# A change to a kernel

A Trainium2 kernel in raw Bass. Each change is traced through the code before it is run; then its result is given, and at the end why.

## The inputs

From the reference program:

~~~python
kernel_name = 'mk_xattn_ffn_d2_seqx_r4_c2a5bc'
~~~

The reference program's inputs, by name, type and shape:

~~~text
x: float32 [2, 1024, 256]
ctx_768: float32 [2, 77, 192]
mask_BxS2_bk0: bool [2, 77]
L0_xattn_ln_x_g: float32 [192]
L0_xattn_ln_x_b: float32 [192]
L0_xattn_ln_l_g: float32 [256]
L0_xattn_ln_l_b: float32 [256]
L0_xattn_qn_g: float32 [64]
L0_xattn_kn_g: float32 [64]
L0_xattn_Wq: float32 [256, 256]
L0_xattn_Wkv: float32 [512, 192]
L0_xattn_Wlkv: float32 [512, 256]
L0_xattn_Wo: float32 [256, 256]
L0_xattn_bo: float32 [256]
L0_ffn_W1: float32 [1024, 256]
L0_ffn_b1: float32 [1024]
L0_ffn_W2: float32 [256, 1024]
L0_ffn_b2: float32 [256]
L0_ffn_scale: float32 []
L1_xattn_Wq: float32 [256, 512]
L1_xattn_Wk: float32 [192, 512]
L1_xattn_Wv: float32 [192, 512]
L1_xattn_Wo: float32 [512, 256]
L1_xattn_bo: float32 [256]
L1_ffn_router_w: float32 [8, 256]
L1_ffn_w1: float32 [8, 256, 1024]
L1_ffn_b1: float32 [8, 1024]
L1_ffn_w2: float32 [8, 1024, 256]
L1_ffn_b2: float32 [8, 256]
~~~

## The kernel

This version passes the check below. Parts that the changes do not touch are left out, as marked.

~~~python
from contextlib import ExitStack
import concourse.bass as bass
from concourse import mybir
F32 = mybir.dt.float32
F32R = mybir.dt.float32r
BF16 = mybir.dt.bfloat16
I32 = mybir.dt.int32
U32 = mybir.dt.uint32
U8 = mybir.dt.uint8
ALU = mybir.AluOpType
ACT = mybir.ActivationFunctionType
AX = mybir.AxisListType
B, S, D, DC, SC = 2, 1024, 256, 192, 77
NT = B * S // 128
H0, DH = 4, 64
NK = 1104
# ... lines 17 to 21 left out
SIZE = {F32: 4, F32R: 4, I32: 4, U32: 4, BF16: 2, U8: 1}
HEADS = [(b, h) for b in range(B) for h in range(H0)]
COLS = [(0, 128), (128, 128), (258, 128), (386, 128), (256, 2)]
ROUTE = [(0, 4), (4, 4), (8, 4), (12, 2), (14, 2)]
# ... lines 26 to 32 stand in the diff
    owed = [0.0] * len(sides)
    for _ in main:
        for i, (side, per) in enumerate(sides):
            owed[i] += per
            while owed[i] >= 1.0:
                owed[i] -= 1.0
                next(side, None)
# ... lines 40 to 44 left out
def spaced(*streams):
    for s_ in streams:
        yield from s_
        yield
# ... lines 49 to 51 left out
def idle(n):
    for _ in range(n):
        yield
# ... lines 55 to 59 left out
def build(nc, A, out, y_dram):
    with ExitStack() as root:
        def sem(name):
            return root.enter_context(nc.semaphore(name))
        ps = root.enter_context(nc.psum_tensor("ps", [128, 8, 512], F32))
        bank = [ps[:, i, :] for i in range(8)]
        base = (nc.sbuf_base + 63) // 64 * 64
        class Arena:
            def __init__(self, at):
                self.at = at
            def __call__(self, name, shape, dt=F32):
                n = 1
                for d in shape[1:]:
                    n *= d
                size = (n * SIZE[dt] + 31) // 32 * 32
                t = nc.alloc_sbuf_tensor_at(name, shape, dt, offset=self.at)
                self.at += size
                assert self.at <= nc.sbuf_usable_end, (name, self.at)
                return t
# ... lines 79 to 98 left out
        RP = Arena(R0.at)
        wqk = [RP(f"wqk{i}", [128, 2, 512], F32R)[:, :, :] for i in range(2)]
        wv = [RP(f"wv{i}", [128, 2, 256], F32R)[:, :, :] for i in range(2)]
        wc = RP("wc", [128, 2, 512])
        ctx0 = RP("ctx0", [SC, B, DC])
        lxg = RP("lxg", [128, 2])
        lxb = RP("lxb", [128, 2])
        ctxT = RP("ctxT", [128, 2, SC + 1])
        qkr = RP("qkr", [128, 4, 256])
        qkn = RP("qkn", [128, 8, 2, 2, DH])
        kcn = RP("kcn", [SC, H0 + 1, DH])
        sq = RP("sq", [128, 2, 512])
        csq = RP("csq", [SC, 256])
# ... lines 112 to 118 stand in the diff
        QA = RA("QA", [128, H0, S], F32R)
        QB = RA("QB", [65, H0, S], F32R)
        KA = RA("KA", [128, H0, NK], F32R)
        KB = RA("KB", [65, H0, NK], F32R)
        VA = [RA(f"VA{i}", [128, 9, H0, 65]) for i in range(2)]
        gg = RA("gg", [128, 3])
        mrow = RA("mrow", [128, B, 80], U8)
        mcol8 = RA("mcol8", [SC, B], U8)
        mcol = RA("mcol", [SC, B])
        mx = RA("mx", [128, 2, 8])
        mxp = RA("mxp", [128, 8, 2])
        mrt = [[RA(f"mrt{i}{j}", [4, 128], F32R) for j in range(2)] for i in range(2)]
        PT = [RA(f"PT{i}", [128, 512]) for i in range(4)]
        ot_at = RA.at
        OT = [RA(f"OT{j}", [65, S], F32R) for j in range(2)]
        wo_in = Arena(ot_at)("wo_in", [65, H0, 258])[:, :, :]
# ... lines 135 to 137 left out
        wqk_in = [PT[2][:, :].rearrange("p (k n) -> p k n", k=2),
# ... lines 139 to 210 left out
        wh2 = [[a(f"wh2{i}{k}", [128, 2048], F32R) for k in range(2)] for i, a in enumerate((s4, Arena(base)))]
# ... lines 212 to 217 left out
        assert s4.at <= sc_at
        def normed_tile(r, i):
            return yr[:, i, :] if r < 3 else yr2[:, 2 * (r - 3) + i, :]
        def turned(r, k, i):
# ... lines 222 to 227 stand in the diff
        d_ln = sem("d_ln")
        d_wqk = sem("d_wqk")
        d_wv = sem("d_wv")
        d_ctx = sem("d_ctx")
        d_gg = sem("d_gg")
        d_rows = sem("d_rows")
# ... lines 234 to 251 left out
        g_wlo = sem("g_wlo")
        g_wo = sem("g_wo")
        g_rq = sem("g_rq")
        g_rc = sem("g_rc")
# ... lines 256 to 269 left out
        p_ht = sem("p_ht")
# ... lines 271 to 293 left out
        v_st = sem("v_st")
# ... lines 295 to 299 left out
        v_mc = sem("v_mc")
        v_qkn = sem("v_qkn")
        v_kcn = sem("v_kcn")
        v_qb = sem("v_qb")
        v_ka = sem("v_ka")
        v_kx = sem("v_kx")
        v_init = sem("v_init")
# ... lines 307 to 338 left out
        a_whi = sem("a_whi")
# ... lines 340 to 346 left out
        a_qa = sem("a_qa")
        a_ka = sem("a_ka")
# ... lines 349 to 371 left out
        def tensor_program(pe):
            busy = [None] * 8
            at = {"unit": 0}
            def side(n):
                return (3, 7 if at["unit"] < 9 else 6)[n % 2]
            def clear(b):
                if busy[b]:
                    pe.wait_ge(*busy[b])
                    busy[b] = None
            def warm(m, n):
                clear(m)
                for _ in range(n):
                    pe.transpose(bank[m][:, 0:128], ident[:, :], ident[:, :])
# ... lines 385 to 398 left out
            def ln(b, pick):
                for g in (2 * b, 2 * b + 1):
                    yield from idle(5)
                    pe.wait_ge(v_z, g + 1)
                    yield from transposed(yb[g % 2], g, pick, lambda k: (a_tsp, 2 * g + k + 1))
# ... lines 404 to 417 left out
            def ctx(b, pick):
                yield from idle(2)
                m = pick(0)
                ctx_turned(b, m)
                yield
                ctx_product(b, m, m)
                yield
                yield
# ... lines 426 to 431 left out
            def project(b, p, j, m):
                w = slice(256 * p, 256 * p + 256)
                clear(m)
# ... lines 435 to 442 stand in the diff
                if b == 0 and j == 0:
                    pe.wait_ge(a_whi, 2)
                    pe.wait_ge(g_wlo, 2)
                two_tiles(b, j, m, wv[0], wv[1]).then_inc(p_v, 1)
                busy[m] = (a_v, 4 * b + j + 1)
            def proj(b, p, pick, with_v):
                n = 0
                for j in range(4):
                    m = pick(n)
                    n += 1
                    project(b, p, j, m)
                    busy[m] = (a_sq, 4 * (2 * b + p) + j + 1)
                    yield
                    yield
                    if with_v:
                        values(b, j, pick(n))
                        n += 1
                        yield
                        yield
                    if j % 2:
                        yield
            def turn_head(h, gi, m):
                for t in range(4):
                    op = pe.transpose(bank[m][:, 128 * t:128 * t + 128],
                                      qkn[:, 4 * gi + t, h % 2, :, :].rearrange("p a d -> p (a d)"), ident[:, :])
                op.then_inc(p_ht, 1)
            def turn_ctx(h, m):
                pe.transpose(bank[m][:, 0:SC], kcn[:, h:h + 2, :].rearrange("p h d -> p (h d)"), ident[0:SC, 0:SC]).then_inc(p_kc, 1)
# ... lines 471 to 492 stand in the diff
                if qt == 0:
                    pe.wait_ge(v_ka, 2 * hi + 2)
                if qt == 4:
                    pe.wait_ge(v_qb, 2 * hi + 2)
                for j in (2, 0, 1):
                    clear(j)
                    op = pe.matmul(ps[:, j, 0:368], QA[:, h, 128 * qt:128 * qt + 128], KA[:, h, 368 * j:368 * j + 368],
                                   start=True, stop=True)
                    busy[j] = (v_mx if j < 2 else v_m3, 8 * hi + qt + 1)
                    if j == 2:
                        op.then_inc(p_m3, 1)
                op.then_inc(p_mx, 1)
            def max_row(hi, hf):
# ... lines 506 to 508 left out
                busy[0] = (a_mrt, 2 * hi + hf + 1)
            def wo_tile(hi, qt):
                h, m = hi % H0, 2 if hi < 7 else LAST_WO[qt]
                c = slice(128 * qt, 128 * qt + 128)
                clear(m)
# ... lines 514 to 521 stand in the diff
                b, h = HEADS[hi]
                units = [(hf, kt) for hf in range(2) for kt in range(9)]
                def pv(u):
                    hf, kt = units[u]
# ... lines 526 to 538 left out
                for u, (hf, kt) in enumerate(units):
# ... lines 540 to 544 left out
                    if u == 0:
                        pe.wait_ge(v_ka, 2 * hi + 2)
# ... lines 547 to 553 left out
                    pe.matmul(bank[m][0:K, :], KB[:, h, ks], QB[:, h, qc], start=False, stop=True).then_inc(p_s, 1)
# ... lines 555 to 759 left out
            def route_pick(r, turn, lb, rb):
# ... lines 761 to 790 left out
                if r >= 2:
# ... lines 792 to 797 left out
                    busy[rb] = (a_scT, r - 1)
                yield
            pe.wait_ge(g_init, 2)
            def first_row():
                clear(0)
                pe.wait_ge(v_mr, 1)
                for t in range(4):
                    op = pe.matmul(bank[0][0:65, 128 * t:128 * t + 128], mx[:, 0, t:t + 1].to_broadcast([128, 65]), ident[:, :],
                                   start=True, stop=True)
                op.then_inc(p_mT, 1)
                busy[0] = (a_mrt, 1)
# ... lines 809 to 814 stand in the diff
            for j in range(4):
                project(0, 0, j, 2 + j)
                if j == 2:
# ... lines 818 to 821 left out
            busy[0] = (v_kcn, 1)
# ... lines 823 to 826 left out
            busy[1] = (a_vc, 2)
            pe.wait_ge(v_qkn, 2)
            pe.wait_ge(a_raw, 4)
# ... lines 830 to 837 stand in the diff
                if qt < 3:
# ... lines 839 to 845 stand in the diff
            for hi in range(8):
                merge(attention(hi), (beside[hi], SIDE_RATE[hi]))
                drain(beside[hi])
# ... lines 849 to 1021 left out
        def vector_program(v):
            made = {"st": 0, "unit": 0}
            def step(op):
                op.then_inc(v_st, 1)
                made["st"] += 1
            def settle():
                v.wait_ge(v_st, made["st"])
            def norm(k, src, n0, n, P=128, twice=False):
# ... lines 1030 to 1041 left out
                v.tensor_scalar(rs[0:P, n0:n0 + n], mv[0:P, n0:n0 + n, 1], scale, eps, ALU.mult, ALU.add).then_inc(v_var, 1)
# ... lines 1043 to 1048 left out
            def centred_x(g):
                v.wait_ge(g_rstd, NORM["ln", g])
# ... lines 1051 to 1056 left out
            def halves_x(g, k, src):
# ... lines 1058 to 1061 left out
                v.tensor_tensor(lo, src[:, :], f(hi), ALU.subtract).then_inc(v_xt, 1)
            def ln(b):
                for g in (2 * b, 2 * b + 1):
                    yield from moments_x(g)
                    if g == 2:
                        v.wait_ge(p_cT, 1)
                    if g == 3:
                        v.wait_ge(p_xt, 4)
                    yield from centred_x(g)
                    for k in range(2):
                        if g == 2 and k == 0:
                            v.wait_ge(p_qk, 8)
                        halves_x(g, k, tsp[k])
                        yield
            def ctx_norm(b):
                v.wait_ge(d_ctx, 16)
                yield from norm(("ctx", b), lambda i: ctx0[:, b, :], 4 * b, 1, P=SC)
            def ctx_centred(b):
                v.wait_ge(g_rstd, NORM["ctx", b])
                v.wait_ge(p_xt, 6 if b else 2)
                v.tensor_scalar(yb[0][0:SC, 0, 0:DC], ctx0[:, b, :], mv[0:SC, 4 * b, 0:1], rs[0:SC, 4 * b:4 * b + 1],
                                ALU.subtract, ALU.mult).then_inc(v_cz, 1)
            def ctx_squares(b):
                v.wait_ge(a_vc, 2 * b + 1)
                step(v.tensor_reduce(ssc[:, 0, :], csq[:, :].rearrange("p (h d) -> p h d", h=H0), AX.X, ALU.add))
# ... lines 1087 to 1093 stand in the diff
                v.tensor_tensor(kcn[:, 0:H0, :], bank[m][0:SC, 0:256].rearrange("p (h d) -> p h d", h=H0),
                                ssc[:, 2, :].unsqueeze(2).to_broadcast([SC, H0, DH]), ALU.mult).then_inc(v_kcn, 1)
            def ctx(b, m):
                yield from ctx_norm(b)
                ctx_centred(b)
                yield
                yield
                ctx_squares(b)
                yield
                ctx_keys(b, m)
                yield
            def squares(q, src):
# ... lines 1106 to 1109 left out
                v.tensor_scalar(ssq[:, 1, c], ssq[:, 0, c], 1.0 / DH, 1e-16, ALU.mult, ALU.max).then_inc(v_ms, 1)
# ... lines 1111 to 1114 left out
            def of_head(row, t0, n, h):
                return ssq[:, row, 4 * t0:4 * t0 + 4 * n].rearrange("p (t j) -> p t j", j=4)[:, :, 2 * h:2 * h + 2]
            def mean_square(t0, n, h, src):
                sums, means = (of_head(row, t0, n, h) for row in range(2))
                step(v.tensor_reduce(sums, src, AX.X, ALU.add))
                settle()
                return v.tensor_scalar(means, sums, 1.0 / DH, 1e-16, ALU.mult, ALU.max)
            def first_squares(q):
                v.wait_ge(a_sq, q + 1)
                src = sq[:, q // 2, 256 * (q % 2):256 * (q % 2) + 256]
                mean_square(2 * q, 2, 0, src.rearrange("p (t j d) -> p t j d", t=2, j=2)).then_inc(v_ms, 1)
            def first_normalised(q):
                v.wait_ge(g_rq, q + 1)
# ... lines 1128 to 1141 stand in the diff
                for j in range(4):
                    squares(4 * P + j, sq[:, j % 2, :])
                    yield
                    yield
                    if with_v:
                        yield
                        yield
                    if j % 2:
                        v.wait_ge(g_rq, 4 * P + j + 1)
                        if j == 1:
# ... lines 1152 to 1190 stand in the diff
                    v.wait_ge(v_mr, 2 * (hi - 1) + qt // 4 + 1)
                v.wait_ge(p_m3, 8 * hi + qt + 1)
                v.tensor_reduce(mxp[:, qt, 1:2], ps[:, 2:3, 0:368], AX.XY, ALU.max).then_inc(v_m3, 1)
                v.wait_ge(p_mx, 8 * hi + qt + 1)
                v.tensor_reduce(mxp[:, qt, 0:1], ps[:, 0:2, 0:368], AX.XY, ALU.max).then_inc(v_mx, 1)
                if qt % 4 == 3:
                    v.wait_ge(v_mx, 8 * hi + qt + 1)
                    v.wait_ge(v_m3, 8 * hi + qt + 1)
                    if hi >= 2:
                        v.wait_ge(p_mT, 2 * (hi - 2) + qt // 4 + 1)
                    v.tensor_reduce(mx[:, hi % 2, qt - 3:qt + 1], mxp[:, qt - 3:qt + 1, :], AX.X, ALU.max).then_inc(v_mr, 1)
            def wo_tile(hi, qt):
                b, m = hi // H0, 2 if hi < 7 else LAST_WO[qt]
                v.wait_ge(p_wo, 8 * hi + qt + 1)
# ... lines 1205 to 1207 left out
                v.scalar_tensor_tensor(xs, bank[m][:, 0:256], rec[:, qt:qt + 1], xs, ALU.mult, ALU.add).then_inc(v_x, 1)
            def attention(hi):
                def ot(hf):
                    qc = slice(512 * hf, 512 * hf + 512)
                    v.wait_ge(a_ot, 2 * hi + hf + 1)
                    v.tensor_tensor(OT[1][:, qc], bank[6 + hf][0:65, :], f(OT[0][:, qc]), ALU.subtract).then_inc(v_ot, 1)
# ... lines 1214 to 1227 left out
            def side(n):
                return (3, 7 if made["unit"] < 9 else 6)[n % 2]
            def lnf_norm(g):
# ... lines 1231 to 1242 left out
                if g % 2 == 0:
# ... lines 1244 to 1247 left out
                    v.tensor_tensor(yl, yb[0][0:17, 0, :], f(yh), ALU.subtract).then_inc(v_lr, 1)
# ... lines 1249 to 1256 left out
            def lower(call, k, half_, m):
                hi, lo = (xt[j][:, k, 512 * half_:512 * half_ + 512] for j in range(2))
                v.wait_ge(a_xt, 2 * (call - 4) + k + 1)
                v.tensor_tensor(lo, bank[m], f(hi), ALU.subtract).then_inc(v_xt, 1)
            def w1_lora(b, pick):
                for n in range(4):
# ... lines 1263 to 1272 left out
                    v.scalar_tensor_tensor(tsp[1 - n % 2][:, :], bank[pick(n)], scl[:, 0:1], w1[:, k, 512 * a:512 * a + 512],
                                           ALU.mult, ALU.add).then_inc(v_we, 1)
# ... lines 1275 to 1396 left out
            def attention1(g):
# ... lines 1398 to 1405 left out
                for t in range(4):
# ... lines 1407 to 1411 left out
                    v.tensor_tensor(PT1[n % 2][1][:, :, :], src, f(PT1[n % 2][0][:, :, :]), ALU.subtract).then_inc(v_pT, 1)
# ... lines 1413 to 1436 left out
            def route_pick(r, lb):
# ... lines 1438 to 1446 left out
                v.tensor_tensor(ls, lv, wide, ALU.subtract).then_inc(v_lg, 1)
# ... lines 1448 to 1453 left out
                v.tensor_tensor(s4_, ls, wide, ALU.mult).then_inc(v_sc, 1)
                v.wait_ge(v_sc, r + 1)
                v.tensor_copy(rep[:, t0 % 8:t0 % 8 + n, :, t0 // 8, :],
                              s4_.unsqueeze(2).to_broadcast([128, n, 8, NE])).then_inc(v_rep, 1)
# ... lines 1458 to 1485 left out
            v.tensor_scalar(mrow[:, :, 0:SC], mrow[:, :, 0:SC], 0, None, ALU.is_equal)
            v.memset(mrow[:, :, SC:80], 1)
            v.memset(kc[:, :], 0.0)
            v.memset(kcn[:, H0, :], 0.0).then_inc(v_init, 1)
# ... lines 1490 to 1492 left out
            first_normalised(1).then_inc(v_qkn, 1)
            first_squares(3)
            first_normalised(2)
# ... lines 1496 to 1514 stand in the diff
                drain(beside[hi])
            two = lambda n: n % 2
            sd, wl, ln_ = last_wo(), both(idle(4), w2_lora(0, ((3, 4), (0, 1)))), both(idle(6), lnf_norm(2))
# ... lines 1518 to 1552 left out
            for n in range(10):
# ... lines 1554 to 1558 left out
                if n < 7:
# ... lines 1560 to 1562 left out
                    v.scalar_tensor_tensor(C_, total, float(1 << (27 - 3 * n)), Q_, ALU.mult, ALU.add).then_inc(v_rnd, 1)
# ... lines 1564 to 1582 left out
            v.tensor_scalar(mk[:, 0, 0:16], ident[:, 0:16], C_.bitcast(F32), None, ALU.mult).then_inc(v_sel, 1)
# ... lines 1584 to 1598 left out
            v.tensor_scalar(posf, posf, 1.0, None, ALU.subtract).then_inc(v_sel, 1)
# ... lines 1600 to 1614 left out
            def index(ex, after=7):
# ... lines 1616 to 1619 left out
                for b in range(B):
# ... lines 1621 to 1623 left out
                    v.tensor_tensor(oh[b][:, :, :], slots[:, :].unsqueeze(1).to_broadcast([128, 8, 128]),
                                    place[:, ts, ex].unsqueeze(2).to_broadcast([128, 8, 128]), ALU.is_equal).then_inc(v_oh, 1)
# ... lines 1626 to 1636 left out
            def gathered(ex):
                gT = GT[ex % 2]
                for n in range(4):
# ... lines 1640 to 1643 left out
                    v.tensor_tensor(gT[1][:, k, cs], bank[2 + k][:, 0:w_], f(gT[0][:, k, cs]), ALU.subtract).then_inc(v_gT, 1)
                    yield
            def rows_out(ex, banks):
# ... lines 1647 to 1649 left out
                for n, (b_, ss_) in enumerate(banks):
                    v.wait_ge(p_yT, 3 * ex + {6: 1, 7: 2, 0: 3}[b_])
                    for i, s in enumerate(ss_):
                        M = COLS[s][1]
                        v.tensor_scalar(ye[ex % 2][0:M, s, :], bank[b_][0:M, 256 * i:256 * i + 256], gate[0:M, ex, s:s + 1], None,
                                        ALU.mult).then_inc(v_ye, 1)
# ... lines 1656 to 1659 left out
            for ex in range(NE):
                side_ = both(gathered(ex + 1) if ex + 1 < NE else idle(0), index(ex + 2) if ex + 2 < NE else idle(0))
                for m in range(8):
# ... lines 1663 to 1670 left out
                    v.tensor_tensor(he[1][:, m, :], het[m % 2][:, :], f(he[0][:, m, :]), ALU.subtract).then_inc(v_he, 1)
                    next(second, None)
                for n_ in range(4):
                    next(side_, None)
                    next(side_, None)
                    if n_ == 0 and ex + 1 < NE:
                        v.wait_ge(a_wh, 2 + 6 * ex + 1)
                        v.tensor_tensor(wh1[1][:, 0:1024], wr[0][:, 0:1024], f(wh1[0][:, 0:1024]), ALU.subtract).then_inc(v_wh, 1)
# ... lines 1679 to 1683 left out
                if ex + 1 < NE:
                    w2n, c = wh2[(ex + 1) % 2], slice(1024, 2048)
                    v.wait_ge(a_wh, 2 + 6 * ex + 6)
                    v.tensor_tensor(w2n[1][:, c], wr[1][:, c], f(w2n[0][:, c]), ALU.subtract).then_inc(v_wh, 1)
            rows_out(NE - 1, ((0, (2, 3)),))
        def scalar_program(a):
            made = {"unit": 0}
            def side(n):
                return (3, 7 if made["unit"] < 9 else 6)[n % 2]
            def copy(dst, src, scale=1.0):
                return a.activation(dst, src, ACT.Copy, scale=scale)
            def ln(b, pick):
                for g in (2 * b, 2 * b + 1):
                    yield from idle(5)
                    for k in range(2):
                        a.wait_ge(p_xt, 2 * g + k + 1)
                        if g:
                            a.wait_ge(v_xt, 2 * (g - 1) + k + 1)
                        a.activation(tsp[k][:, :], bank[pick(k)], ACT.Identity, bias=lnb[:, k:k + 1],
                                     scale=lng[:, k:k + 1]).then_inc(a_tsp, 1)
                        yield
# ... lines 1705 to 1714 left out
            def ctx_squares(b, m):
                a.wait_ge(p_kv, 4 if b else 1)
                if b:
                    a.wait_ge(v_mc, 1)
                a.activation(csq[:, :], bank[m][0:SC, 0:256], ACT.Square).then_inc(a_vc, 1)
            def ctx_values(b, m):
                a.wait_ge(p_kv, 2 * b + 2)
                copy(VA[b][0:SC, 8, :, 0:64], bank[m][0:SC, 256:512].rearrange("p (h d) -> p h d", h=H0)).then_inc(a_vc, 1)
            def ctx(b, m):
                yield from idle(2)
                ctx_turned(b, m)
                yield
                ctx_squares(b, m)
                ctx_values(b, m)
                yield
                yield
            def values(b, j, m):
                a.wait_ge(p_v, 4 * b + j + 1)
                copy(VA[b][:, 2 * j:2 * j + 2, :, 0:64],
                     bank[m].rearrange("p (t h d) -> p t h d", t=2, h=H0)).then_inc(a_v, 1)
            def proj(b, p, pick, with_v):
                P, n = 2 * b + p, 0
                for j in range(4):
                    m = pick(n)
                    n += 1
                    q = 4 * P + j
                    a.wait_ge(p_qk, q + 1)
                    if P == 1 and j == 0:
                        a.wait_ge(v_init, 2)
                    if j % 2 == 0:
                        a.wait_ge(v_qkn, 2 * P + j // 2)
                    copy(qkr[:, 2 * (j % 2):2 * (j % 2) + 2, :].rearrange("p t n -> p (t n)"), bank[m])
                    a.wait_ge(v_ms, q - 1)
                    a.activation(sq[:, j % 2, :], bank[m], ACT.Square).then_inc(a_sq, 1)
                    yield
                    yield
                    if with_v:
                        values(b, j, pick(n))
                        n += 1
                        yield
# ... lines 1755 to 1768 stand in the diff
                copy(KB[0:64, h, c], f(KA[0:64, h, c])).then_inc(a_kb, 1)
            def high_ctx(H):
                h = H % H0
# ... lines 1772 to 1790 stand in the diff
            def max_row(hi, hf):
                i = hi % 2
                a.wait_ge(p_mT, 2 * hi + hf + 1)
                if hi >= 2 and rows_sent(hi - 2, hf):
                    a.wait_ge(d_mrow[2 * i + hf], 16 * rows_sent(hi - 2, hf))
                copy(mrt[i][hf][:, :], ps[0:4, 0, 0:128], -1.0).then_inc(a_mrt, 1)
            def attention(hi):
                b = hi // H0
                def ot(hf):
                    qc = slice(512 * hf, 512 * hf + 512)
                    a.wait_ge(p_pv, 18 * hi + 9 * hf + 9)
# ... lines 1802 to 1808 stand in the diff
                    n, K = 18 * hi + u, 128 if u % 9 < 8 else SC
                    a.wait_ge(p_s, n + 1)
                    if n == 0:
                        a.wait_ge(v_xt, 4)
                        a.wait_ge(g_wlo, 2)
# ... lines 1814 to 1828 left out
            def upper(call, k, half_, m):
                a.wait_ge(p_xt, 2 * call + k + 1)
                copy(xt[0][:, k, 512 * half_:512 * half_ + 512], bank[m]).then_inc(a_xt, 1)
# ... lines 1832 to 1840 left out
            def w1_lora(b):
                for n in range(4):
# ... lines 1843 to 1846 left out
                    copy(w1e[0][:, k, c], tsp[1 - n % 2][:, :]).then_inc(a_we, 1)
                    yield
            def w2_lora(b):
                for k in range(2):
                    yield
                    for r in (1, 3):
# ... lines 1853 to 1856 left out
                        copy(w2e[0][:, kt - 2:kt + 1:2, :], tsp[r // 2][:, :].rearrange("p (r n) -> p r n", r=2)).then_inc(a_w2e, 1)
                        yield
            def ffn1(g, banks):
                H = hT[g % 2]
                for m in range(8):
# ... lines 1862 to 1870 left out
                    if m % 4 != 1:
                        a.wait_ge(a_g, 8 * g + m + 1)
                        copy(H[0][:, m, :], htmp[m % 3][:, :]).then_inc(a_hT, 1)
                    yield
            def keys_values(pick):
                yield from idle(6)
                a.wait_ge(g_hT, 16)
                for n in range(8):
                    b, k, c = n // 4, n // 2 % 2, slice(308 * (n % 2), 308 * (n % 2) + 308)
                    a.wait_ge(p_wk, n + 1)
                    copy(WK[0][:, b, k, c], bank[pick(n)][:, 0:308]).then_inc(a_wk, 1)
# ... lines 1882 to 1910 left out
            def exps(n):
                a.wait_ge(v_sub, n + 1)
                a.activation(Pb[n % 3][:, 0:616], Pb[n % 3][:, 0:616], ACT.Exp, scale=DH ** -0.5).then_inc(a_exp, 1)
            def attention1(g):
# ... lines 1915 to 1920 left out
                for t in range(4):
# ... lines 1922 to 1926 left out
                    copy(PT1[n % 2][0][:, :, :], src).then_inc(a_pT, 1)
# ... lines 1928 to 1947 left out
            def route_pick(r, turn, rb):
                t0, n = ROUTE[r]
                if r < 3:
                    for k in range(2):
# ... lines 1952 to 1954 left out
                        copy(xf[:, k, :], bank[turn[k % len(turn)]]).then_inc(a_xf, 1)
# ... lines 1956 to 1967 left out
                if r >= 2:
                    c = 128 * (t0 - 8)
                    a.wait_ge(p_repT, r - 1)
                    copy(scT[:, c:c + 128 * n], bank[rb][:, 0:128 * n]).then_inc(a_scT, 1)
                yield
            def halved(dst, src, landed):
                a.wait_ge(*landed)
                copy(dst, src).then_inc(a_whi, 1)
            def first_squares(q):
# ... lines 1977 to 1980 left out
                copy(qkr[:, q, :].rearrange("p (t n) -> p t n", t=2), src[:, :, 128:256]).then_inc(a_raw, 1)
            def second_squares():
                a.wait_ge(a_raw, 4)
                a.wait_ge(v_ms, 4)
                a.activation(sq[:, :, :].rearrange("p a n -> p (a n)"), qkr[:, :, :].rearrange("p a n -> p (a n)"),
                             ACT.Square).then_inc(a_raw, 1)
            halved(wqk[0][:, :, 0:256], wqk_in[0], (d_wqk, 16))
# ... lines 1988 to 1992 left out
            halved(wv[0], wv_in, (d_wv, 16))
            for q in range(3):
                first_squares(q)
            ctx_turned(0, 0)
# ... lines 1997 to 2024 stand in the diff
                drain(beside[hi])
            two = lambda n: n % 2
            sd = both(idle(5), w2_lora(0))
# ... lines 2028 to 2053 left out
            def gathered(ex):
                for n in range(4):
# ... lines 2056 to 2060 left out
                    copy(GT[ex % 2][0][:, k, 258 * c:258 * c + w_], bank[2 + k][:, 0:w_]).then_inc(a_gT, 1)
# ... lines 2062 to 2064 left out
            for j, w_ in enumerate((wh1, wh2[0])):
                a.wait_ge(d_we[j], 16)
                copy(w_[0][:, :], wr[j][:, :]).then_inc(a_wh, 1)
            drain(gathered(0))
            for ex in range(NE):
                side_ = gathered(ex + 1) if ex + 1 < NE else idle(0)
                for m in range(8):
# ... lines 2072 to 2080 left out
                    if m % 4 != 3:
# ... lines 2082 to 2084 left out
                        copy(he[0][:, m, :], het[m % 2][:, :]).then_inc(a_he, 1)
                for s in range(4):
                    next(side_, None)
                    next(side_, None)
                    if ex + 1 < NE and s < 3:
# ... lines 2090 to 2097 left out
                        for i in range(2):
                            if s == 0:
                                c = slice(1024 * i, 1024 * i + 1024)
                                copy(wh1[0][:, c], wr[0][:, c]).then_inc(a_wh, 1)
                            else:
                                c = slice(1024 * (s - 1) + 512 * i, 1024 * (s - 1) + 512 * i + 512)
                                copy(w2n[:, c], wr[1][:, c]).then_inc(a_wh, 1)
# ... lines 2105 to 2113 left out
        def gpsimd_program(g_):
            made = {"st": 0}
            def step(op):
                op.then_inc(g_st, 1)
                made["st"] += 1
            def settle():
                g_.wait_ge(g_st, made["st"])
# ... lines 2121 to 2123 left out
            def add_row(g):
                g_.tensor_tensor(x[:, 4 * g:4 * g + 4, :], x[:, 4 * g:4 * g + 4, :],
                                 row2[:, :].unsqueeze(1).to_broadcast([128, 4, D]), ALU.add).then_inc(g_row, 1)
            def proj(P):
                for j in range(4):
                    c = slice(8 * j, 8 * j + 8)
                    g_.wait_ge(v_ms, 4 * P + j + 1)
                    g_.tensor_tensor(ssq[:, 2, c], ssq[:, 1, c], half[:, 0:8], ALU.pow).then_inc(g_rq, 1)
            def roots_of_head(t0, n, h):
                out_, in_ = (ssq[:, row, 4 * t0:4 * t0 + 4 * n].rearrange("p (t j) -> p t j", j=4)[:, :, 2 * h:2 * h + 2]
                             for row in (2, 1))
                return g_.tensor_tensor(out_, in_, half[:, 0:2 * n].rearrange("p (t j) -> p t j", j=2), ALU.pow)
            def low(dst, src, high, n):
# ... lines 2137 to 2143 stand in the diff
                    factors(("lnf", g), 4 * g, 4)
                g_.wait_ge(v_z, 4 + g + 1)
                add_row(g)
            def w1_lora(b):
                for n in range(4):
                    k, c = n // 2, slice(512 * (n % 2), 512 * (n % 2) + 512)
                    g_.wait_ge(a_we, 4 * b + n + 1)
                    g_.tensor_tensor(w1e[1][:, k, c], tsp[1 - n % 2][:, :], f(w1e[0][:, k, c]), ALU.subtract).then_inc(g_w1e, 1)
            def w2_lora(b):
                for k in range(2):
                    yield
                    for r in (1, 3):
                        w_ = slice(2 * r + k - 2, 2 * r + k + 1, 2)
                        g_.wait_ge(a_w2e, 4 * b + 2 * k + r // 2 + 1)
                        g_.tensor_tensor(w2e[1][:, w_, :], tsp[r // 2][:, :].rearrange("p (r n) -> p r n", r=2), f(w2e[0][:, w_, :]),
                                         ALU.subtract).then_inc(g_w2e, 1)
                        yield
            def ffn1(g):
                H = hT[g % 2]
                for m in range(8):
                    if m % 2:
# ... lines 2165 to 2168 left out
                        g_.tensor_tensor(H[1][:, m, :], htmp[m % 3][:, :], f(H[0][:, m, :]), ALU.subtract).then_inc(g_hT, 1)
                    yield
            def both_factors(k, n0, n):
                factors(k, n0, n)
                g_.wait_ge(g_rstd, NORM[k])
                g_.tensor_tensor(nmr[:, n0:n0 + n], nmr[:, n0:n0 + n], rs[:, n0:n0 + n], ALU.mult).then_inc(g_nmr, 1)
# ... lines 2175 to 2177 left out
            def normed(n):
                pbh = Pb[n % 3][:, 0:616].rearrange("p (h s) -> p h s", h=H1)
                g_.wait_ge(v_rec, n + 1)
                g_.tensor_tensor(pbh, pbh, sm[:, n % 3, 2, :].unsqueeze(2).to_broadcast([128, H1, SC]), ALU.mult).then_inc(g_pb, 1)
# ... lines 2182 to 2264 left out
            low(wqk[1][:, :, 0:256], wqk_in[0], wqk[0][:, :, 0:256], 1)
            factors(("ctx", 0), 0, 1, SC)
            low(wv[1], wv_in, wv[0], 2)
            step(g_.memset(wo_in[:, :, 256:258], 0.0))
            settle()
            step(g_.memset(wo_in[64:65, 1:H0, 0:256], 0.0))
            settle()
            g_.memset(wo_in[64:65, :, 256:257], 1.0).then_inc(g_wo, 1)
            g_.wait_ge(g_wo, 1)
            for q in range(4):
# ... lines 2275 to 2284 stand in the diff
            factors(("ctx", 1), 4, 1, SC)
            root_c(1)
            proj(2)
            proj(3)
            g_.wait_ge(d_rows, 64)
# ... lines 2290 to 2293 left out
            g_.wait_ge(p_ht, 16)
# ... lines 2295 to 2364 left out
            for ex in range(NE):
                if ex + 1 < NE:
                    c = slice(1024, 2048)
                    g_.wait_ge(a_wh, 2 + 6 * ex + 2)
                    g_.tensor_tensor(wh1[1][:, c], wr[0][:, c], f(wh1[0][:, c]), ALU.subtract).then_inc(g_wh, 1)
# ... lines 2370 to 2372 left out
                if ex + 1 < NE:
                    w2n = wh2[(ex + 1) % 2]
                    for i in range(2):
                        c = slice(512 * i, 512 * i + 512)
                        g_.wait_ge(a_wh, 2 + 6 * ex + 2 + i + 1)
                        g_.tensor_tensor(w2n[1][:, c], wr[1][:, c], f(w2n[0][:, c]), ALU.subtract).then_inc(g_wh, 1)
# ... lines 2379 to 2498 left out
    I = {k: np.asarray(v) for k, v in inputs.items()}
# ... lines 2500 to 2509 left out
        "wqk": np.stack([tiled(np.concatenate([W[:, c + d:c + d + 64] for d in (0, 64) for W in (Wlkv[:256].T, I["L0_xattn_Wq"].T)],
                                              axis=1)) for c in (0, 128)]),
# ... lines 2512 to 2542 left out
~~~

## The check

Each version is built for the chip and then run in the instruction-level simulator with its race detector on. The run must end, and the outputs must be finite and agree with the reference within bounds. A version can fail by a data race, a semaphore race, a deadlock, NaN or inf, wrong values, a read of memory that it has not written, or a refusal by the build. The simulator fills memory that was never written with NaN and refuses most reads of bytes that still belong to an earlier tile. The race detector takes semaphore waits and drains, with what follows from them, as order. Queue order serves between TensorE's matmuls and transposes, except in the row-tile case below; on another engine it does not order a compute instruction's write after an earlier compute instruction's read, whatever the distance. It also counts as data races, when nothing orders them, two engines on one PSUM bank and 32-partition quadrant, reads included; two matmuls from different row tiles of one tiling mode into one bank and quadrant; and two Pool instructions in which different Q7 cores both read or both write the same 16 partitions, the cores being counted from each operand's start partition. A wait on an engine's compute instruction covers its earlier compute instructions. Most reads of SBUF or PSUM bytes last written under another tensor's name are refused, padding included.

## Change 1, to the kernel above

~~~diff
--- before.py
+++ after.py
@@ -26,7 +26,7 @@
 LEAVE = (0, 1, 4, 2, 3)
 MAX_AT = (6, 7, 9, 10, 12, 13, 15, 16)
 LAST_WO = (0, 1, 2, 0, 1, 0, 1, 2)
-SIDE_RATE = (1.5, 1.4, 1.4, 1.0, 1.0, 1.0, 1.0, 1.0)
+SIDE_RATE = (1.8, 1.4, 1.4, 1.0, 1.0, 1.0, 1.0, 1.0)
 def f(ap):
     return ap.bitcast(F32)
 def merge(main, *sides):
@@ -112,7 +112,8 @@
         ssq = RP("ssq", [128, 3, 32])
         ssc = RP("ssc", [SC, 3, H0])
         kc = RP("kc", [128, 82])
-        RA = Arena(RP.at + 8960)
+        kfirst = RP("kfirst", [64, 1])
+        RA = Arena(RP.at + 8928)
         wo_at = RA.at
         wo = [RA(f"wo{i}", [65, H0, 258], F32R)[:, :, :] for i in range(2)]
         qa_at = RA.at
@@ -222,6 +223,7 @@
             return xf[:, k, 128 * i:128 * i + 128] if r < 3 else xf2[:, k, 256 * (r - 3) + 128 * i:256 * (r - 3) + 128 * i + 128]
         def turns(r):
             return 2 * r + 2 if r < 3 else r + 4
+        at_bank = {}
         yd = y_dram.rearrange("(t p) d -> p t d", p=128)
         od = out.rearrange("(t p) d -> p t d", p=128)
         d_x = [sem(f"d_x{g}") for g in range(4)]
@@ -435,8 +437,8 @@
                 if j % 2 == 0:
                     pe.wait_ge(v_xt, 2 * (2 * b + j // 2) + 2)
                 if b == 0 and j == 0:
-                    pe.wait_ge(a_whi, 2 * p + 1)
-                    pe.wait_ge(g_wlo, 2 * p + 1)
+                    pe.wait_ge(a_whi, 3 * p + 1)
+                    pe.wait_ge(g_wlo, 3 * p + 1)
                 two_tiles(b, j, m, wqk[0][:, :, w], wqk[1][:, :, w]).then_inc(p_qk, 1)
             def values(b, j, m):
                 clear(m)
@@ -471,22 +473,23 @@
             def head(b, h, pick):
                 H = 4 * b + h
                 for gi in range(2):
-                    m = pick(2 * gi)
+                    m = at_bank["head", H, gi] = pick(2 * gi)
                     clear(m)
                     if H == 1:
                         pe.wait_ge(v_init, 2)
                     else:
                         pe.wait_ge(v_qkn, 2 * (H // 2) + gi + 1)
                     turn_head(h, gi, m)
-                    busy[m] = (v_qb, 2 * H + 2) if gi else (v_kx, H + 1)
+                    busy[m] = (v_qb, 2 * H + gi + 1)
                     yield
                     if gi == 0:
-                        m = pick(1)
+                        m = at_bank["ctx", H] = pick(1)
                         clear(m)
                         pe.wait_ge(v_kcn, b + 1)
                         turn_ctx(h, m)
                         busy[m] = (v_kx, H + 1)
-                        yield
+                    yield
+                    yield
                     yield
             def max_tile(hi, qt):
                 h = hi % H0
@@ -514,8 +517,8 @@
                 if qt % 4 == 0:
                     pe.wait_ge(v_ot, 2 * hi + qt // 4 + 1)
                 if hi == 0 and qt == 0:
-                    pe.wait_ge(a_whi, 4)
-                    pe.wait_ge(g_wlo, 4)
+                    pe.wait_ge(a_whi, 3)
+                    pe.wait_ge(g_wlo, 3)
                 three(bank[m][:, 0:258], [((OT[0][:, c], OT[1][:, c]), (wo[0][:, h, :], wo[1][:, h, :]))]).then_inc(p_wo, 1)
                 busy[m] = (v_x, 8 * hi + qt + 1)
             def attention(hi):
@@ -809,6 +812,8 @@
             two = lambda n: n % 2
             warm(7, 40)
             for g in range(2):
+                if g:
+                    warm(5, 12)
                 pe.wait_ge(v_z, g + 1)
                 drain(transposed(yb[g], g, lambda k: (0, 1, 6, 7)[2 * g + k], lambda k: (a_tsp, 2 * g + k + 1)))
             warm(5, 16)
@@ -830,8 +835,9 @@
             turn_head(0, 1, 3)
             pe.wait_ge(v_kcn, 1)
             turn_ctx(0, 5)
+            at_bank["head", 0, 0], at_bank["head", 0, 1], at_bank["ctx", 0] = 6, 3, 5
             busy[5], busy[6], busy[3] = (v_kx, 1), (v_qb, 1), (v_qb, 2)
-            values(0, 0, 2)
+            values(0, 0, 4)
             pe.wait_ge(a_qa, 1)
             for qt in range(4):
                 max_tile(0, qt)
@@ -839,7 +845,7 @@
                     values(0, qt + 1, (7, 6, 7)[qt])
             first_row()
             pe.wait_ge(v_qb, 1)
-            beside = [spaced(idle(2), head(0, 1, side), proj(0, 1, side, False), head(0, 2, side)), spaced(head(0, 3, side), ln(1, side), ctx(1, side)),
+            beside = [spaced(idle(3), head(0, 1, side), proj(0, 1, side, False), head(0, 2, side)), spaced(head(0, 3, side), ln(1, side), ctx(1, side)),
                       spaced(proj(1, 0, side, True), head(1, 0, side)), spaced(head(1, 1, side)),
                       spaced(proj(1, 1, side, False), head(1, 2, side)), spaced(head(1, 3, side)),
                       spaced(lnf(0, side), lnf(1, side)), spaced(w1_lora(0, side))]
@@ -1087,7 +1093,7 @@
                 settle()
                 v.tensor_scalar(ssc[:, 1, :], ssc[:, 0, :], 1.0 / DH, 1e-16, ALU.mult, ALU.max).then_inc(v_mc, 1)
             def ctx_keys(b, m):
-                v.wait_ge(g_rc, 2 * b + 1)
+                v.wait_ge(g_rc, 3 * b + 1)
                 v.wait_ge(a_vc, 2 * b + 2 if b else 1)
                 if b:
                     v.wait_ge(p_kc, 4)
@@ -1128,14 +1134,17 @@
                 return v.tensor_tensor(qkn[:, 2 * q:2 * q + 2, 0, :, :],
                                        bank[2 + q].rearrange("p (t j d) -> p t j d", t=2, j=4)[:, :, 0:2, :],
                                        of_head(2, 2 * q, 2, 0).unsqueeze(3).to_broadcast([128, 2, 2, DH]), ALU.mult)
-            def second_squares():
+            def second_squares(i):
                 v.wait_ge(a_raw, 5)
-                mean_square(0, 8, 1, sq[:, :, :].rearrange("p a (t j d) -> p (a t) j d", t=4, j=2)).then_inc(v_mc, 1)
+                mean_square(4 * i, 4, 1, sq[:, i, :].rearrange("p (t j d) -> p t j d", t=4, j=2)).then_inc(v_mc, 1)
             def second_normalised():
-                v.wait_ge(g_rc, 2)
-                v.tensor_tensor(qkn[:, :, 1, :, :], qkr[:, :, :].rearrange("p a (t j d) -> p (a t) j d", t=2, j=2),
-                                of_head(2, 0, 8, 1).unsqueeze(3).to_broadcast([128, 8, 2, DH]), ALU.mult).then_inc(v_init, 1)
-                yield
+                for i in range(2):
+                    v.wait_ge(g_rc, 2 + i)
+                    op = v.tensor_tensor(qkn[:, 4 * i:4 * i + 4, 1, :, :],
+                                         qkr[:, 2 * i:2 * i + 2, :].rearrange("p a (t j d) -> p (a t) j d", t=2, j=2),
+                                         of_head(2, 4 * i, 4, 1).unsqueeze(3).to_broadcast([128, 4, 2, DH]), ALU.mult)
+                    yield
+                op.then_inc(v_init, 1)
                 yield
             def proj(b, p, with_v):
                 P = 2 * b + p
@@ -1152,39 +1161,45 @@
                             v.wait_ge(p_ht, 4 * P)
                         normalised(2 * j - 2, 4, qkr[:, :, :].rearrange("p t n -> p (t n)")).then_inc(v_qkn, 1)
                         yield
-            def low_q(H, gi, m):
+            def low_q(H, gi):
                 h, c = H % H0, slice(512 * gi, 512 * gi + 512)
                 v.wait_ge(a_qa, 2 * H + gi + 1)
-                v.tensor_tensor(QB[0:64, h, c], bank[m][64:128, :], f(QA[64:128, h, c]), ALU.subtract).then_inc(v_qb, 1)
-            def low_k(H, gi, m):
+                v.tensor_tensor(QB[0:64, h, c], bank[at_bank["head", H, gi]][64:128, :], f(QA[64:128, h, c]),
+                                ALU.subtract).then_inc(v_qb, 1)
+            def low_k(H, gi):
                 h, c = H % H0, slice(512 * gi, 512 * gi + 512)
                 v.wait_ge(a_ka, 2 * H + gi + 1)
-                return v.scalar_tensor_tensor(KA[64:128, h, c], bank[m][0:64, :], gg[0:64, 2:3], f(KA[0:64, h, c]),
-                                              ALU.mult, ALU.subtract)
-            def ctx_kept(H, m, first):
+                return v.scalar_tensor_tensor(KA[64:128, h, c], bank[at_bank["head", H, gi]][0:64, :], gg[0:64, 2:3],
+                                              f(KA[0:64, h, c]), ALU.mult, ALU.subtract)
+            def first_key(H):
+                v.wait_ge(p_ht, 2 * H + 1)
+                step(v.tensor_copy(kfirst[:, :], bank[at_bank["head", H, 0]][0:64, 0:1]))
+            def ctx_kept(H):
                 v.wait_ge(p_kc, H + 1)
-                step(v.tensor_copy(kc[0:64, 0:SC], bank[m][0:64, 0:SC]))
-                settle()
-                v.copy_predicated(kc[0:64, 0:80], mrow[0:64, H // H0, :],
-                                  bank[first][0:64, 0:1].to_broadcast([64, 80])).then_inc(v_kx, 1)
+                step(v.tensor_copy(kc[0:64, 0:SC], bank[at_bank["ctx", H]][0:64, 0:SC]))
+                settle()
+                v.copy_predicated(kc[0:64, 0:80], mrow[0:64, H // H0, :], kfirst[:, 0:1].to_broadcast([64, 80])).then_inc(v_kx, 1)
             def low_ctx(H):
                 h = H % H0
                 v.wait_ge(a_kc, H + 1)
                 return v.scalar_tensor_tensor(KA[64:128, h, 1024:1104], kc[0:64, 0:80], gg[0:64, 2:3],
                                               f(KA[0:64, h, 1024:1104]), ALU.mult, ALU.subtract)
-            def head(b, h, pick):
+            def head(b, h):
                 H = 4 * b + h
-                first = pick(0)
-                low_k(H, 0, first).then_inc(v_ka, 1)
-                yield
-                low_q(H, 0, first)
-                yield
-                ctx_kept(H, pick(1), first)
+                yield
+                first_key(H)
+                low_k(H, 0).then_inc(v_ka, 1)
+                yield
+                low_q(H, 0)
+                yield
+                ctx_kept(H)
                 yield
                 low_ctx(H)
-                low_k(H, 1, pick(2)).then_inc(v_ka, 1)
-                yield
-                low_q(H, 1, pick(2))
+                yield
+                low_k(H, 1).then_inc(v_ka, 1)
+                yield
+                low_q(H, 1)
+                yield
                 yield
             def max_tile(hi, qt):
                 if qt % 4 == 0 and hi:
@@ -1496,19 +1511,22 @@
             ctx_squares(0)
             first_normalised(3).then_inc(v_qkn, 1)
             ctx_keys(0, 0)
-            low_k(0, 0, 6).then_inc(v_ka, 1)
-            ctx_kept(0, 5, 6)
-            low_k(0, 1, 3)
+            first_key(0)
+            low_k(0, 0).then_inc(v_ka, 1)
+            ctx_kept(0)
+            low_k(0, 1)
             low_ctx(0).then_inc(v_ka, 1)
             max_tile(0, 0)
-            low_q(0, 0, 6)
-            for qt in range(1, 4):
-                max_tile(0, qt)
-            low_q(0, 1, 3)
-            second_squares()
-            beside = [spaced(second_normalised(), head(0, 1, side), proj(0, 1, False), head(0, 2, side)), spaced(head(0, 3, side), ln(1), ctx(1, 3)),
-                      spaced(proj(1, 0, True), head(1, 0, side)), spaced(head(1, 1, side)),
-                      spaced(proj(1, 1, False), head(1, 2, side)), spaced(head(1, 3, side)),
+            low_q(0, 0)
+            max_tile(0, 1)
+            second_squares(0)
+            max_tile(0, 2)
+            second_squares(1)
+            max_tile(0, 3)
+            low_q(0, 1)
+            beside = [spaced(second_normalised(), head(0, 1), proj(0, 1, False), head(0, 2)), spaced(head(0, 3), ln(1), ctx(1, 3)),
+                      spaced(proj(1, 0, True), head(1, 0)), spaced(head(1, 1)),
+                      spaced(proj(1, 1, False), head(1, 2)), spaced(head(1, 3)),
                       spaced(lnf(0, side), lnf(1, side)), spaced(w1_lora(0, side))]
             for hi in range(8):
                 merge(attention(hi), (beside[hi], SIDE_RATE[hi]))
@@ -1755,14 +1773,15 @@
                         yield
                     if j % 2:
                         yield
-            def high_q(H, gi, m):
-                h, c = H % H0, slice(512 * gi, 512 * gi + 512)
+            def high_q(H, gi, half_):
+                h, c, m = H % H0, slice(512 * gi, 512 * gi + 512), at_bank["head", H, gi]
                 a.wait_ge(p_ht, 2 * H + gi + 1)
-                copy(QA[64:128, h, c], bank[m][64:128, :])
-                copy(QA[0:64, h, c], bank[m][64:128, :]).then_inc(a_qa, 1)
-            def high_k(H, gi, m):
+                op = copy(QA[64 - 64 * half_:128 - 64 * half_, h, c], bank[m][64:128, :])
+                if half_:
+                    op.then_inc(a_qa, 1)
+            def high_k(H, gi):
                 a.wait_ge(p_ht, 2 * H + gi + 1)
-                copy(KA[0:64, H % H0, 512 * gi:512 * gi + 512], bank[m][0:64, :], gg[0:64, 2:3]).then_inc(a_ka, 1)
+                copy(KA[0:64, H % H0, 512 * gi:512 * gi + 512], bank[at_bank["head", H, gi]][0:64, :], gg[0:64, 2:3]).then_inc(a_ka, 1)
             def again_k(H, gi):
                 h, c = H % H0, slice(512 * gi, 512 * gi + 512)
                 a.wait_ge(a_ka, 2 * H + gi + 1)
@@ -1772,19 +1791,24 @@
                 a.wait_ge(v_kx, H + 1)
                 copy(KA[0:64, h, 1024:1104], kc[0:64, 0:80], gg[0:64, 2:3])
                 copy(KB[0:64, h, 1024:1104], kc[0:64, 0:80], gg[0:64, 2:3]).then_inc(a_kc, 1)
-            def head(b, h, pick):
+            def head(b, h):
                 H = 4 * b + h
                 if b:
                     a.wait_ge(p_pv, 18 * (h + 1))
-                high_k(H, 0, pick(0))
-                high_q(H, 0, pick(0))
+                high_k(H, 0)
+                yield
+                high_q(H, 0, 0)
+                yield
+                high_q(H, 0, 1)
                 yield
                 again_k(H, 0)
                 yield
                 high_ctx(H)
                 yield
-                high_k(H, 1, pick(2))
-                high_q(H, 1, pick(2))
+                high_k(H, 1)
+                high_q(H, 1, 0)
+                yield
+                high_q(H, 1, 1)
                 yield
                 again_k(H, 1)
                 yield
@@ -1802,7 +1826,7 @@
                     if hi:
                         a.wait_ge(p_wo, 8 * (hi - 1) + 4 * hf + 4)
                     elif hf == 0:
-                        a.wait_ge(g_wlo, 4)
+                        a.wait_ge(g_wlo, 3)
                     copy(OT[0][:, qc], bank[6 + hf][0:65, :]).then_inc(a_ot, 1)
                 for u in range(18):
                     made["unit"] = u
@@ -1997,28 +2021,30 @@
             first_squares(3)
             ctx_squares(0, 0)
             a.wait_ge(v_init, 1)
-            high_k(0, 0, 6)
-            high_q(0, 0, 6)
-            high_k(0, 1, 3)
+            high_k(0, 0)
+            high_q(0, 0, 0)
+            high_q(0, 0, 1)
+            high_k(0, 1)
             high_ctx(0)
             ctx_values(0, 1)
-            high_q(0, 1, 3)
+            values(0, 0, 4)
+            high_q(0, 1, 0)
+            high_q(0, 1, 1)
             again_k(0, 0)
-            values(0, 0, 2)
+            second_squares()
+            values(0, 1, 7)
             again_k(0, 1)
-            values(0, 1, 7)
-            second_squares()
+            a.wait_ge(g_wo, 1)
+            halved(wo[0], wo_in, (d_rows, 64))
+            values(0, 2, 6)
             halved(wqk[0][:, :, 256:512], wqk_in[1], (d_f, 16))
-            values(0, 2, 6)
             values(0, 3, 7)
             a.wait_ge(p_mT, 1)
             copy(QB[64:65, 0, 0:512], bank[0][64:65, :], -1.0).then_inc(a_mrt, 1)
-            a.wait_ge(g_wo, 1)
-            halved(wo[0], wo_in, (d_rows, 64))
-            beside = [spaced(idle(2), head(0, 1, side), proj(0, 1, side, False), head(0, 2, side)),
-                      spaced(head(0, 3, side), ln(1, side), ctx(1, 3)),
-                      spaced(proj(1, 0, side, True), head(1, 0, side)), spaced(head(1, 1, side)),
-                      spaced(proj(1, 1, side, False), head(1, 2, side)), spaced(head(1, 3, side)),
+            beside = [spaced(idle(3), head(0, 1), proj(0, 1, side, False), head(0, 2)),
+                      spaced(head(0, 3), ln(1, side), ctx(1, 3)),
+                      spaced(proj(1, 0, side, True), head(1, 0)), spaced(head(1, 1)),
+                      spaced(proj(1, 1, side, False), head(1, 2)), spaced(head(1, 3)),
                       spaced(lnf(0, side), lnf(1, side)), spaced(w1_lora(0))]
             for hi in range(8):
                 merge(attention(hi), (beside[hi], SIDE_RATE[hi]))
@@ -2137,7 +2163,7 @@
                 g_.wait_ge(a_whi, n)
                 g_.tensor_tensor(dst, src, f(high), ALU.subtract).then_inc(g_wlo, 1)
             def root_c(b):
-                g_.wait_ge(v_mc, 2 * b + 1)
+                g_.wait_ge(v_mc, 3 * b + 1)
                 g_.tensor_tensor(ssc[:, 2, :], ssc[:, 1, :], half[0:SC, 0:4], ALU.pow).then_inc(g_rc, 1)
             def lnf(g):
                 if g != 2:
@@ -2275,10 +2301,11 @@
                 g_.wait_ge(v_ms, q + 1)
                 roots_of_head(2 * q, 2, 0).then_inc(g_rq, 1)
             root_c(0)
-            low(wqk[1][:, :, 256:512], wqk_in[1], wqk[0][:, :, 256:512], 3)
-            g_.wait_ge(v_mc, 2)
-            roots_of_head(0, 8, 1).then_inc(g_rc, 1)
-            low(wo[1], wo_in, wo[0], 4)
+            low(wo[1], wo_in, wo[0], 3)
+            for i in range(2):
+                g_.wait_ge(v_mc, 2 + i)
+                roots_of_head(4 * i, 4, 1).then_inc(g_rc, 1)
+            low(wqk[1][:, :, 256:512], wqk_in[1], wqk[0][:, :, 256:512], 4)
             proj(1)
             for g in (2, 3):
                 factors(("ln", g), 4 * g, 4)
~~~

### Trace

1. Hunks in order.
- `SIDE_RATE[0]` 1.5→1.8: interleave of `beside[0]` only.
- `kfirst` [64,1] added (32 B); `RA` gap 8960→8928, so `RA` starts at the same byte.
- `at_bank` dict: PE's bank choices, read by the other programs.
- `project`: waits `a_whi`, `g_wlo` at `3*p+1`.
- PE `head`: records banks, `busy[m] = (v_qb, 2*H+gi+1)`, more yields.
- `wo_tile`: waits 4→3.
- `warm(5, 12)` added; `values(0,0,·)` bank 2→4; `idle(3)`.
- `ctx_keys` `g_rc` `3*b+1`; `second_squares`, `second_normalised` split in halves.
- DVE `first_key` (new read of a head bank), `ctx_kept` uses `kfirst`; `head` and prologue reordered.
- ACT `high_q` split; `ot` waits `g_wlo` 3; prologue reordered, `halved(wo[0])` ahead of `wqk` half 2.
- Pool: `root_c` `3*b+1`; `low(wo)` third, roots in two halves, `low(wqk)` fourth.

2. `a_whi`/`g_wlo`. ACT order: wqk first half 1, wv 2, wo 3, wqk second half 4 (if lines 1988–1992 add none; the old constants 3 and 4 agree). Pool `low` calls: 1, 2, 3 (wo), 4 (wqk). `project` p=1 waits 4, `wo_tile` waits 3, `ot` (OT aliases `wo_in`) waits `g_wlo` 3, which is the Pool read of `wo_in` and follows `a_whi` 3. The numbers match. `wqk_in[1]` is now read last; the exp at `n == 0` waits `g_wlo` 2 only, but where `wqk_in[1]` lives, and so what guards its overwrite, is not settled by the printed lines.

3. `v_mc`/`g_rc`. `v_mc`: ctx 0 → 1, halves → 2, 3, ctx 1 → 4; `root_c(1)` waits 4. `g_rc`: 1, 2, 3, 4; `second_normalised` waits 2, 3; `ctx_keys(1)` waits 4. `v_init` still rises once, on the second op, which covers the first. ACT `proj` waits `v_init` 2 before overwriting `qkr`, and that DVE op follows both reads of `sq`. Counts agree.

4. `first_key` on PSUM against ScalarE. The line is `v.wait_ge(p_ht, 2*H+1)` then `tensor_copy(kfirst, bank[...][0:64, 0:1])`: DVE reads quadrants 0–1 of the head bank. ACT `high_k(H, 0)` has `a.wait_ge(p_ht, 2*H+gi+1)` then copies `bank[...][0:64, :]`: same bank, same quadrants 0–1, released by the same value of `p_ht`. For H=0: bank 6, both wait `p_ht` ≥ 1.

5. Does anything order the two reads for H=0? DVE sequence: `first_normalised(3)`, `ctx_keys(0, 0)`, `first_key(0)`, `low_k(0, 0)`. The wait `a_ka` ≥ 1 is inside `low_k`, after `first_key`. DVE's earlier waits on ACT: `a_tsp` (`halves_x`), `a_sq` (first_squares), `a_vc` ≥ 1 in `ctx_squares(0)` and `ctx_keys` (`2*b+2 if b else 1` = 1). ACT raises `a_vc` to 1 at `ctx_squares(0, 0)`, which stands before `high_k(0, 0)`. The wait `g_rc` 1 traces to `v_mc` 1, DVE's own op, and Pool's earlier waits `a_whi` 2, also before `high_k`. So `first_key(0)` is not after `high_k(0, 0)`.

6. The reverse direction. ACT before `high_k(0, 0)` waits `v_init` ≥ 1, the `kcn` memset at the start of the DVE program, long before `first_key`. Its other wait is `p_ht` ≥ 1, the PE `turn_head` into bank 6; PE before it waits `v_qkn` 2, an op before `first_key`, and `first_key` itself waits on that `p_ht`, so it cannot precede it. `first_key` increments only `v_st`, which only DVE's `settle` waits on. No path exists either way.

7. Old code, for contrast: the DVE read of `bank[first][0:64, 0:1]` sat in `ctx_kept`, after `low_k(H, 0)` with `a_ka` ≥ 2H+1, hence after ACT's read of quadrants 0–1. ACT's `high_q` reads 64:128, other quadrants. The move of that read ahead of `low_k` drops that cover. The Trainium skill, "PSUM — Partial Sum Buffer", states that any two engines on one bank and quadrant collide, ScalarE read with VectorE read included and whatever the columns, and the check counts this as a data race. The pair is unordered on every schedule; in `head(b, h)` the same order `first_key(H)`, `low_k(H, 0)` repeats it for H=1..7.

8. `kfirst` itself. Written by `first_key` through `step`, read by `copy_predicated` after `settle()`, which waits for all steps. Next write `first_key(H+1)` after the read for H: same engine, write after read; `low_ctx(H)` waits `a_kc` H+1, ACT `high_ctx` waits `v_kx` H+1, which the predicated copy raises. That chain closes it. fp32 SBUF output on 64 partitions is legal; `kc`, `mrow`, `kfirst` all start at partition 0, so the SBUF inputs share a start. The 32 bytes come out of the 8960-byte gap; its users are left out.

9. Release of head bank gi=0. `busy = (v_qb, 2H+1)`: `low_q(H, 0)` waits `a_qa` 2H+1 (after `high_k` and both `high_q` halves) and follows `first_key`, `low_k`. All readers are covered. Prologue `busy[6] = (v_qb, 1)` likewise; `values(0, 2, 6)` waits `low_q(0, 0)`, issued after `max_tile(0, 0)`.

10. `values(0, 0, 4)`. No printed prologue line sets `busy[4]` before this `clear(4)`; bank 4 was read by `first_normalised(2)`, ahead of `v_qkn` 2, which PE awaits, and by ACT ahead of `a_raw` 4. ACT order `ctx_values(0,1)`, `values(0,0,4)`, `high_q(0,1,·)`: waits `p_v` 1, which PE issues with no need of later ACT work. `warm(5, 12)` writes bank 5 before `project(0,0,3,5)`, on the PE queue.

11. Prologue deadlock. DVE `second_squares(0)` needs `a_raw` 5; ACT reaches it after `again_k(0,0)`, needing PE results and `v_init` 1, `v_kx` 1 and `v_ms` 4, which DVE raises before `second_squares(0)`. ACT `values(0,1,7)` follows PE `max_tile(0,0)`, needing `a_qa` 1, `v_ka` 2 (`a_kc` 1): available. ACT `values(0,2,6)` needs PE `max_tile(0,1)` and `v_qb` 1, both before DVE's `second_squares(0)`. `values(0,3,7)` needs `max_tile(0,2)` and `a_v` 2. No cycle here. Interleaving inside `attention` is partly left out; any hang there comes later than step 7.

12. `at_bank` lookups need `tensor_program` traced before the vector and scalar programs; the call order is left out. A wrong order would stop the build, which the printed lines do not show.

13. Weighing. The semaphore renumbering agrees throughout and the prologue has no cycle. The fault met first should be the riskless-looking `first_key(0)`: DVE read of bank 6, partitions 0–63, against ACT `high_k(0, 0)` reading the same bank and quadrants, both released by `p_ht` ≥ 1 with no wait between them. It holds on every schedule and arises in the prologue, ahead of any possible later hang or value error. A data race is forecast.

Verdict before the run: it fails with a data race (chance of passing: 5 in 100).

### Result

The version failed with a data race.

~~~text
PsumBankConflict: PSUM bank conflict (core 0): DVE READ(ps) and the earlier Activation READ(ps) both use PSUM bank 6, partitions 0-31, and nothing orders them: the earlier instruction is Activation instruction #18 and engine DVE is only synchronized with Activation instructions through #17.
Prior Instruction I-8797 : ACT Activation wait:S[p_ht]>=1 out=[dt.float32r@KA_93_set:[[4416, 64], [1, 512]]] in=[dt.float32@ps_set+3072:[[4096, 64], [1, 512]], 0, dt.float32@gg_97_set+2:[[3, 64], [1, 1]], 0] func=ActivationFunctionType.Copy  update:S[a_ka]++1
Current Instruction I-6598 : DVE TensorCopy wait:S[p_ht]>=1 out=[dt.float32@kfirst_88_set:[[1, 64], [1, 1]]] in=[dt.float32@ps_set+3072:[[4096, 64], [1, 1]]]  update:S[v_st]++1
~~~

## Trying a fix

Step 4 of the trace found this fault, and steps 5 to 7 hold. DVE I-6598 is `first_key(0)`; I-8797, Activation #18, is `high_k(0, 0)`. DVE knows Activation only through #17. The repair needs `a_ka` at least 2H+1 before `first_key` reads.

~~~diff
--- before.py
+++ after.py
@@ -1173,5 +1173,5 @@
                                               f(KA[0:64, h, c]), ALU.mult, ALU.subtract)
             def first_key(H):
-                v.wait_ge(p_ht, 2 * H + 1)
+                v.wait_ge(a_ka, 2 * H + 1)
                 step(v.tensor_copy(kfirst[:, :], bank[at_bank["head", H, 0]][0:64, 0:1]))
             def ctx_kept(H):
~~~

`high_k(H, 0)` raises `a_ka` to 2H+1 after its own `p_ht` wait, so the new wait orders `first_key` after both ScalarE's read and the PE write, for every head. ScalarE's later `high_q` reads of that bank stay in partitions 64–127. `low_k(H, 0)`, next in line, already made this wait, so no count or new deadlock arises. The remaining risk is a second fault in left-out lines, such as the guard of `wqk_in[1]` or the merged schedule; a pass is likelier. Chance of passing: 80 in 100.

The patched version passed the check.

The run confirms that waiting for `a_ka` ≥ `2 * H + 1` in `first_key` clears every fault the check finds; the patched version was not run on a chip. The patch cures the fault. It removes only the overlap of the small read with ScalarE's `high_k(H, 0)`, which is the fault itself; `low_k` next in line makes the same wait anyway. Placing `first_key(H)` after `low_k(H, 0)` would also order the two reads.

## Why change 1 failed

The rule comes from the check and from the Trainium skill, "PSUM — Partial Sum Buffer": two engines may not access one bank and quadrant at once, reads included.

In the passing kernel the read of the first key column stood in `ctx_kept`, behind `low_k(H, 0)` and its `a_ka` wait.

On a chip. Harm would come whenever the two reads overlap: that page reports a collision error and wrong read data (not run).

The trace in hindsight. Steps 4 to 6 decided it: same bank, same quadrants, same `p_ht` value, no wait either way. Step 7's repeat for H=1..7 is not settled: `head` keeps the same order, but the waits of `attention` interleaved with it are partly left out, and the run stopped at H = 0; the try's remark that steps 5 to 7 hold is too wide there. Step 6 rests in one clause on a wait whose place matters: the printed `pe.wait_ge(v_qkn, 2)` stands, with the `a_raw` wait, before `turn_head(0, 1, 3)`, and the lines around the transpose into bank 6 are partly left out. The step's conclusion does not need that clause, because `first_key` itself waits on that transpose.

Steps 2, 8, 10, 11 and 12 rested partly on left-out lines: the overwrite of `wqk_in[1]`, the 32 bytes for `kfirst`, `busy[4]`, the interleave in `attention`, the `at_bank` order. The failing version built, which settles step 12; the patched version passed, which settles the others for the simulator only.

To carry over. When a PSUM read is moved ahead of a wait on another engine, check which other engines access the same bank and quadrant; the moved read must be ordered against each such access, reads included, not only after the producer.
